# A change to a kernel

A Trainium2 kernel in raw Bass. Each change is traced through the code before it is run; then its result is given, and at the end why.

## The inputs

From the reference program:

~~~python
kernel_name = 'mk_perceiver_d1_seqx_r8_d3f6a2'
~~~

The reference program's inputs, by name, type and shape:

~~~text
x: float32 [1, 128, 512]
ctx_4096: float32 [1, 2048, 512]
mask_BxSxS2_ff0: float32 [1, 128, 2048]
L0_xattn_wq: float32 [512, 4096]
L0_xattn_wk: float32 [512, 1024]
L0_xattn_wv: float32 [512, 1024]
L0_xattn_wo: float32 [4096, 512]
L0_attn_in_proj_w: float32 [18560, 512]
L0_attn_conv_w: float32 [10240, 1, 4]
L0_attn_conv_b: float32 [10240]
L0_attn_dt_bias: float32 [128]
L0_attn_A_log: float32 [128]
L0_attn_D: float32 [128]
L0_attn_norm_weight: float32 [8192]
L0_attn_out_proj_w: float32 [512, 8192]
L0_ffn_weight_quantized: int32 [131072]
L0_ffn_weight_scales: float32 [512, 32]
L0_ffn_weight_zero_points: int32 [512, 32]
L0_ffn_bias: float32 [512]
~~~

## The kernel

This version passes the check below. Parts that the changes do not touch are left out, as marked.

~~~python
from contextlib import ExitStack
import numpy as np
import concourse.bass as bass
# ... lines 4 to 9 stand in the diff
X_AXIS = mybir.AxisListType.X
P = 128
DM = 512
KC = DM // P
SK = 2048
KB = SK // 512
KT = SK // P
G = 8
HG = 4
DH = 128
INTER = 8192
# ... lines 21 to 24 left out
MH = 128
# ... lines 26 to 29 left out
QG = 32
PAIRS = (slice(0, KC // 2), slice(KC // 2, KC))
# ... lines 32 to 37 stand in the diff
def at_least(eng, sem, count):
    if not isinstance(count, int) or count > 0:
        eng.wait_ge(sem, count)
def keep_wait_apart(eng):
    eng.nop(nofuse=True)
def build(nc, x, mask, ctx_t, rope_k_cos, rope_k_sin, rope_q_cos, rope_q_sin, wk, wv, wq, wo, w_dt, w_bc,
          w_hs, w_gate, w_out, conv_w, conv_b, dt_bias, a_log, d_skip, norm_w, q_packed, q_scale, q_zero,
          q_bias, out):
    with ExitStack() as whole:
        def sb(name, shape, dt=F32, scope=whole):
            return scope.enter_context(nc.sbuf_tensor(name, shape, dt))
# ... lines 49 to 56 left out
        ident = sb("ident", [P, P])
        ones = sb("ones", [P, P])
        ones_r = sb("ones_r", [P, P], F32R)
        ident_r = sb("ident_r", [P, P], F32R)
# ... lines 61 to 68 left out
        k_hi = sb("k_hi", [P, SK], F32R, attn)
        k_lo = sb("k_lo", [P, SK], F32R, attn)
        v_hi = sb("v_hi", [P, KT, DH], F32R, attn)
# ... lines 72 to 78 stand in the diff
        sb("rope_a_first", [P, 512], F32, third)
# ... lines 80 to 89 left out
        pt_hi = [pt_hi_01[:, 0, :], pt_hi_01[:, 1, :], pt_hi_2[:, :]]
        pt_lo = [pt_lo_01[:, 0, :], pt_lo_01[:, 1, :], pt_lo_2[:, :]]
# ... lines 92 to 97 left out
        wqo_raw = sb("wqo_raw", [P, KC, 512], F32, arriving)
# ... lines 99 to 104 left out
        cos_q = sb("cos_q", [P, DH // 2], F32, attn)
        sin_q = sb("sin_q", [P, DH // 2], F32, attn)
        block_max = sb("block_max", [P, HG, KB], F32, attn)
        neg_max = sb("neg_max", [P, HG], F32, attn)
        row_sum = sb("row_sum", [P, HG], F32, attn)
        inv_hi = sb("inv_hi", [P, HG], F32R, attn)
        inverse = sb("inverse", [P, HG], F32, attn)
# ... lines 112 to 118 left out
        output.close()
# ... lines 120 to 125 stand in the diff
        arriving = ExitStack()
        w_gate_sb = sb("w_gate_sb", [P, 2, KC, 512], F32, arriving)
        arriving.close()
# ... lines 129 to 131 left out
        w_dt_sb = sb("w_dt_sb", [P, KC, MH], F32, mam)
# ... lines 133 to 191 left out
        bank = [whole.enter_context(nc.psum_tensor(f"bank{i}", [P, 512], F32)) for i in range(8)]
        ring_a = bank[0:4]
        ring_b = bank[4:6]
        pv_bank, oq_bank = bank[6], bank[7]
        last_pv_bank = [pv_bank, ring_a[1]]
# ... lines 197 to 202 stand in the diff
        bc_bank = [bank[0], bank[2], bank[3], bank[4]]
# ... lines 204 to 207 left out
        def ygT_bank(t, c):
# ... lines 209 to 211 left out
                return bank[0]
# ... lines 213 to 236 stand in the diff
        block = whole.enter_context(nc.Block())
        @block.sync
        def _(sp):
            sp.dma_start(xres[:, :], x).then_inc(s["xres_ready"], 16)
            sp.dma_start(wk_raw[:, :, :], wk[0]).then_inc(s["wk_in"], 16)
            def load_context(b):
                sp.dma_start(ctx_raw[:, b, :, :], ctx_t[:, :, b * 512:(b + 1) * 512]).then_inc(ctx_in[b], 16)
            def load_rope_k(b):
                blk = slice(b * 512, (b + 1) * 512)
                sp.dma_start(cos_k[:, blk], rope_k_cos[:, blk]).then_inc(rope_k_in[b], 16)
                sp.dma_start(sin_k[:, blk], rope_k_sin[:, blk]).then_inc(rope_k_in[b], 16)
            for i, two in enumerate(PAIRS):
# ... lines 249 to 256 stand in the diff
            load_rope_k(1)
# ... lines 258 to 260 left out
            sp.dma_start(mask_sb[:, :], mask).then_inc(s["mask_in"], 16)
            sp.wait_ge(s["qproj_ready"], 1)
            sp.dma_start(wqo_raw[:, :, :], wq[1]).then_inc(s["wq_in"], 16)
            sp.wait_ge(s["kproj_ready"], KB)
# ... lines 265 to 281 stand in the diff
                sp.dma_start(decay[:, slot, :, :].rearrange("p h l -> p (h l)"),
                             decay_rows[c, :].partition_broadcast(P)).then_inc(decay_in[slot], 16)
            sp.wait_ge(s["vproj_ready"], KB * G)
            sp.dma_start(packed[:, :, :], q_packed).then_inc(s["dequant_in"], 16)
            sp.dma_start(scale_sb[:, :, :], q_scale).then_inc(s["dequant_in"], 16)
# ... lines 287 to 293 stand in the diff
            sp.dma_start(cb[:, :], conv_b).then_inc(s["small_in"], 16)
            sp.dma_start(nw[:, :], norm_w).then_inc(s["small_in"], 16)
# ... lines 296 to 299 left out
            sp.dma_start(bias_bc[:, :], q_bias.partition_broadcast(P)).then_inc(s["bias_in"], 16)
            sp.wait_ge(s["scores_ready"], HG * KB * G)
            for i in range(2):
                if i == 1:
                    sp.wait_ge(s["pv_ready"], G + 1)
                sp.dma_start(w_bc_sb[:, i, :, :], w_bc[2 + i]).then_inc(bc_in[i], 16)
            for i in range(2):
                sp.wait_ge(s["bc_mm"], i + 1)
                sp.dma_start(w_gate_sb[:, i, :, :], w_gate[i]).then_inc(gate_in[i], 16)
# ... lines 309 to 344 left out
        def _(pe):
            def pairs(dst, left_hi, left_lo, right_hi, right_lo, first, last):
                pe.matmul(dst, left_hi, right_hi, start=first, stop=False)
                pe.matmul(dst, left_hi, right_lo, start=False, stop=False)
                return pe.matmul(dst, left_lo, right_hi, start=False, stop=last)
# ... lines 350 to 361 left out
            def first_head(g):
                return isinstance(g, int) and g == 0
            def project_k_block(g, b):
                if b == 0:
                    pe.wait_ge(s["wk_lo_ready"], g + 1)
                if not first_head(g):
                    pe.wait_ge(s["scores_masked"], HG * KB * g - KB + b + 1)
                for c in range(KC):
                    if first_head(g):
                        pe.wait_ge(s["ctx_lo_ready"], 2 * b + c // 2 + 1 if b < 3 else 7)
                    last = pairs(ring_a[b][:, :], wk_hi[:, c, :], wk_lo[:, c, :],
                                 ctx_hi[:, c, b * 512:(b + 1) * 512], ctx_lo[:, c, b * 512:(b + 1) * 512],
                                 c == 0, c == KC - 1)
                last.then_inc(s["kproj_ready"], 1)
# ... lines 376 to 386 left out
            def transpose_q(g):
                pe.wait_ge(s["qrope_add"], g + 1)
                if not first_head(g):
                    pe.wait_ge(s["v_lo_ready"], KB * g - 1)
                for h in range(HG):
                    last = pe.transpose(ring_b[0][:, h * P:(h + 1) * P].bitcast(F32R),
                                        rope_a_r[:, 0, h * P:(h + 1) * P], ident_r[:, :])
                last.then_inc(s["qT_mm"], 1)
            def project_qk_and_first_v(g):
# ... lines 396 to 403 stand in the diff
                if b == 0:
                    pe.wait_ge(s["wv_lo_ready"], g + 1)
                if not first_head(g):
                    pe.wait_ge(s["krope_mul"], KB * g + b + 1)
                elif b == 2:
                    pe.wait_ge(s["krope_mul"], 1)
                elif b == 3:
                    pe.wait_ge(s["v_copied"], 1)
                dst = first_v_bank[b] if first_head(g) else ring_a[b]
                for c in range(KC):
                    last = pairs(dst[:, :], wv_hi[:, c, :], wv_lo[:, c, :],
                                 ctx_hi[:, c, b * 512:(b + 1) * 512], ctx_lo[:, c, b * 512:(b + 1) * 512],
                                 c == 0, c == KC - 1)
                last.then_inc(s["vproj_ready"], 1)
# ... lines 418 to 427 stand in the diff
                    dst = ring_b[b % 2][:, t * P:(t + 1) * P]
                    if first_head(g):
                        last = pe.transpose(dst, first_v[b][:, t * P:(t + 1) * P], ident[:, :])
# ... lines 431 to 433 left out
            def scores(g):
                pe.wait_ge(s["qT_lo_ready"], g + 1)
                for h in range(HG):
                    for b in range(KB):
                        j = KB * h + b
                        if h == 0:
                            if b < 2:
                                pe.wait_ge(s["xres_ready"], HG * g + 16 - HG + b + 1)
                            pe.wait_ge(s["k_lo_ready"], KB * g + b + 1)
                            pe.wait_ge(s["v_copied"], KB * g + b + 1)
                        else:
                            pe.wait_ge(s["scores_masked"], HG * KB * g + j - KB + 1)
                        pairs(ring_a[b][:, :], qT_hi[:, h, :], qT_lo[:, h, :], k_hi[:, b * 512:(b + 1) * 512],
# ... lines 447 to 483 stand in the diff
                    pe.wait_ge(s["probs_ready"], HG * (G - 1) + 2)
                    pe.wait_ge(s["v_lo_ready"], KB * G)
                elif u == HALF_STEPS:
                    pe.wait_ge(s["probs_ready"], HG * G - 1)
                    pe.wait_ge(s["last_exp"], KB)
                if u >= 2:
                    pe.wait_ge(s["pt_lo_ready"], KT * (G - 1) + u - 1)
# ... lines 491 to 495 left out
            def last_values(u):
                pair, step = u // HALF_STEPS, u % HALF_STEPS
# ... lines 498 to 502 left out
                if step == HALF_STEPS - 1:
                    last.then_inc(s["pv_ready"], 1)
            def last_project_out(pair, half):
                dst, cols = (oq_bank, bank[0])[half], HALVES[half]
                pe.wait_ge(s["attn_lo_ready"], G + pair)
                for h in (2 * pair, 2 * pair + 1):
# ... lines 509 to 515 stand in the diff
                        pe.wait_ge(s["scores_masked"], HG * KB * G - KB + 1)
# ... lines 517 to 523 stand in the diff
                        last_values(u - 2)
                last_values(KT - 2)
                pe.wait_ge(s["wo_lo_ready"], G)
# ... lines 527 to 532 left out
            def project_out(g):
                pe.wait_ge(s["wo_lo_ready"], g + 1)
                pe.wait_ge(s["attn_lo_ready"], g + 1)
                pe.wait_ge(s["inverse_ready"], g + 1)
                for h in range(HG):
# ... lines 538 to 544 stand in the diff
            project_q(0)
            project_k_block(0, 1)
            project_v_block(0, 0)
# ... lines 548 to 565 left out
            scores(G - 1)
            attend_last()
# ... lines 568 to 574 stand in the diff
            def project_transposed(dst, w, done):
# ... lines 576 to 603 left out
            def last_out(i, half):
# ... lines 605 to 608 left out
                if i == 0 and half == 0:
                    pe.wait_ge(s["out_added"], n)
                for t in range(4):
                    pe.wait_ge(s["ygT_lo_ready"], 4 * (2 * n + i) + t + 1)
# ... lines 613 to 619 stand in the diff
                at_least(pe, s["x_ready"], c)
                for t in range(4):
                    last = pe.transpose(bank[3][:, t * P:(t + 1) * P].bitcast(F32R), hsT_r[:, i, t, :], ident_r[:, :])
# ... lines 623 to 717 left out
            for dst, cols in zip((bank[5], bank[0]), HALVES):
# ... lines 719 to 722 left out
                last.then_inc(s["ffn_mm"], 1)
        @block.scalar
        def _(act):
            def wq_high(g):
                act.wait_ge(s["wq_in"], 16 * (g + 1))
                act.activation(wqo_hi[:, :, :], wqo_raw[:, :, :], ACT.Copy).then_inc(s["wq_hi_ready"], 1)
            def wo_high(g):
# ... lines 730 to 736 stand in the diff
                act.wait_ge(s["qT_mm"], g + 1)
                act.activation(qT_hi[:, :, :].rearrange("p h t -> p (h t)"), ring_b[0][:, :], ACT.Copy)\
# ... lines 739 to 743 left out
            def q_and_k_high(g):
                k_high(g, 0)
                q_high(g)
                k_high(g, 1)
# ... lines 748 to 756 stand in the diff
            def v_high(g, b):
                act.wait_ge(s["vT_mm"], KB * g + b + 1)
                act.activation(v_hi[:, 4 * b:4 * b + 4, :].rearrange("p t d -> p (t d)"), ring_b[b % 2][:, :],
                               ACT.Copy).then_inc(s["v_hi_ready"], 1)
            def v_rest(g):
                for b in range(KB - 1):
# ... lines 763 to 765 left out
                    if b + 2 < KB:
                        v_copy(g, b + 2)
            def last_exp_block(b):
# ... lines 769 to 803 stand in the diff
            act.wait_ge(first_ctx_in[0], 16)
# ... lines 805 to 837 left out
            act.activation(rope_b[:, 1, :], first_v_bank[KB - 1][:, :], ACT.Copy).then_inc(s["v_copied"], 1)
            v_high(0, 2)
# ... lines 840 to 860 stand in the diff
            act.wait_ge(s["dt_step"], 2)
            act.activation(dt_t[:, 1, :], dt_t[:, 0, :], ACT.Exp).then_inc(s["dt_act"], 1)
            act.wait_ge(s["dt_act"], 1)
            act.activation(dt_t[:, 2, :], dt_t[:, 1, :], ACT.Ln, bias=1.0).then_inc(s["dt_act"], 1)
            for i in range(BCC):
                act.wait_ge(s["bc_mm"], i + 1)
                for t in range(4):
                    tile = 4 * i + t
                    act.activation(bc_acc[:, tile, :], bc_bank[i][:, t * P:(t + 1) * P], ACT.Identity,
                                   bias=cb[:, INTER // P + tile:INTER // P + tile + 1],
                                   scale=cw[:, INTER // P + tile, 3:4]).then_inc(s["bc_tap"], 1)
# ... lines 872 to 893 left out
            def tap_step(n, i):
# ... lines 895 to 898 left out
                for t in range(4):
                    act.activation(conv[:, i, t, :], hs_bank(n, i)[:, t * P:(t + 1) * P], ACT.Identity,
                                   bias=cb[:, bass.ds(4 * c + t, 1)],
                                   scale=cw[:, bass.ds(4 * c + t, 1), 3:4].rearrange("p a b -> p (a b)"))\
# ... lines 903 to 910 left out
            def chunk_act(n, i, last_chunk):
# ... lines 912 to 941 left out
                for t in range(4):
                    act.activation((y_last_hi if last_chunk else y_gT_hi)[:, t, :], ygT_bank(t, c)[:, t * P:(t + 1) * P], ACT.Identity,
                                   scale=nw[:, bass.ds(4 * c + t, 1)]).then_inc(s["ygT_hi_ready"], 1)
# ... lines 945 to 971 left out
        def _(dve):
# ... lines 973 to 984 left out
            def k_rotate(g, b):
                blk, slot = slice(b * 512, (b + 1) * 512), (b + 1) % 2
                dve.wait_ge(s["kproj_ready"], KB * g + b + 1)
                if b == 0 and not (isinstance(g, int) and g == 0):
                    dve.wait_ge(s["k_lo_ready"], KB * g)
                    dve.wait_ge(s["vT_mm"], KB * g)
                if b == 1:
                    dve.wait_ge(s["qT_mm"], g + 1)
                if b >= 2:
                    dve.wait_ge(s["k_lo_ready"], KB * g + b - 1)
                dve.tensor_tensor(rope_a[:, slot, :], ring_a[b][:, :], cos_k[:, blk], ALU.mult)
                dve.tensor_tensor(rope_b[0:64, slot, :], ring_a[b][64:128, :], sin_k[64:128, blk], ALU.mult)
                dve.tensor_tensor(rope_b[64:128, slot, :], ring_a[b][0:64, :], sin_k[0:64, blk], ALU.mult)\
                    .then_inc(s["krope_mul"], 1)
                dve.wait_ge(s["krope_mul"], KB * g + b + 1)
                dve.tensor_tensor(rope_a[:, slot, :], rope_a[:, slot, :], rope_b[:, slot, :], ALU.add)\
                    .then_inc(s["krope_add"], 1)
            def q_rotate(g):
# ... lines 1003 to 1010 left out
                dve.tensor_tensor(qb[:, :, 1, :], q[:, :, 0, :], sin, ALU.mult).then_inc(s["qrope_mul"], 1)
# ... lines 1012 to 1014 left out
            def q_low(g):
                dve.wait_ge(s["qT_hi_ready"], g + 1)
# ... lines 1017 to 1028 stand in the diff
                dve.tensor_tensor(v_lo[:, 4 * b:4 * b + 4, :].rearrange("p t d -> p (t d)"), ring_b[b % 2][:, :],
                                  v_hi[:, 4 * b:4 * b + 4, :].rearrange("p t d -> p (t d)").bitcast(F32),
                                  ALU.subtract).then_inc(s["v_lo_ready"], 1)
            def row_max(g, h):
                dve.wait_ge(s["scores_masked"], HG * KB * g + KB * (h + 1))
                dve.tensor_reduce(neg_max[:, h:h + 1], block_max[:, h, :], X_AXIS, ALU.max, negate=True)\
                    .then_inc(s["neg_max_ready"], 1)
# ... lines 1036 to 1042 stand in the diff
                            out=probs[:, h, b * 512:(b + 1) * 512], in0=ring_a[b][:, :],
                            in1=mask_sb[:, b * 512:(b + 1) * 512], scale=1.0, scalar=LOWEST, op0=ALU.add, op1=ALU.max,
                            accum_out=block_max[:, h, b:b + 1]).then_inc(s["scores_masked"], 1)
# ... lines 1046 to 1064 left out
            def last_sums_step(t):
                if t == 2:
                    dve.wait_ge(s["probs_ready"], HG * G - 1)
                    last_invert(first_three, G)
                if t == 3:
                    last_split_inverse(first_three, 1)
                if t == 5:
                    last_diagonal(last_diag_hi, first_three, inv_sum)
                if t == 6:
                    dve.wait_ge(s["inv_lo_ready"], 1)
                    last_diagonal(last_diag_lo, first_three, inv_lo)
                if t == 8:
                    dve.wait_ge(s["last_exp"], KB)
                    dve.tensor_reduce(row_sum[:, fourth], block_max[:, HG - 1, :], X_AXIS, ALU.add)\
                        .then_inc(s["last_sum_ready"], 1)
                    dve.wait_ge(s["last_sum_ready"], 1)
                    last_invert(fourth, G + 1)
                if t == 9:
                    last_split_inverse(fourth, 2)
                if t == 10:
                    last_diagonal(last_diag_hi, fourth, inv_sum)
                    dve.wait_ge(s["inv_lo_ready"], 2)
                    last_diagonal(last_diag_lo, fourth, inv_lo).then_inc(s["diag_ready"], 1)
# ... lines 1088 to 1094 stand in the diff
                two = slice(2 * pair, 2 * pair + 2)
                dve.wait_ge(s["attn_hi_ready"], G + pair)
                dve.tensor_tensor(attn_lo[:, two, :].rearrange("p h t -> p (h t)"),
                                  probs[:, 1, 256 * pair:256 * (pair + 1)],
                                  attn_hi[:, two, :].rearrange("p h t -> p (h t)").bitcast(F32), ALU.subtract)\
                    .then_inc(s["attn_lo_ready"], 1)
            def inverse_sums(g):
                dve.wait_ge(s["probs_ready"], HG * (g + 1))
# ... lines 1103 to 1122 stand in the diff
                dve.scalar_tensor_tensor(xres[:, :], head_out_bank[h][:, :], inverse[:, h:h + 1], xres[:, :], ALU.mult,
                                         ALU.add).then_inc(s["xres_ready"], 1)
# ... lines 1125 to 1129 left out
            dve.wait_ge(s["xres_ready"], 16)
# ... lines 1131 to 1133 left out
            def ctx_low(b, i, pieces=slice(0, KC)):
                dve.wait_ge(s["ctx_hi_ready"], i)
                dve.tensor_tensor(ctx_lo[:, pieces, b * 512:(b + 1) * 512], ctx_raw[:, b, pieces, :],
# ... lines 1137 to 1143 stand in the diff
            dve.tensor_tensor(qx_lo[:, :, :].rearrange("p c t -> p (c t)"), oq_bank[:, :],
                              qx_hi[:, :, :].rearrange("p c t -> p (c t)").bitcast(F32), ALU.subtract)\
                .then_inc(s["qx_lo_ready"], 1)
            ctx_low(0, 2, PAIRS[1])
            for two, high, low in zip(PAIRS, ("first_wq_hi", "wq_hi_ready"), ("first_wq_lo", "wq_lo_ready")):
                dve.wait_ge(s[high], 1)
                dve.tensor_tensor(wqo_lo[:, two, :], wqo_raw[:, two, :], wqo_hi[:, two, :].bitcast(F32), ALU.subtract)\
# ... lines 1151 to 1157 stand in the diff
            first_k_rotate(0)
# ... lines 1159 to 1165 left out
            v_low(0, 2)
# ... lines 1167 to 1173 stand in the diff
                v_low(g + 1, 1)
# ... lines 1175 to 1178 left out
            def low_digits():
                dve.wait_ge(s["dequant_in"], 48)
# ... lines 1181 to 1185 left out
            def subtract_zeros(rows):
                dve.wait_ge(s["digits_ready"], 2)
                for o in rows:
                    dve.tensor_tensor(levels[:, o, :].rearrange("p (g k) -> p g k", g=QG),
                                      digits[:, o, :, :].rearrange("p (g k) two -> p g (k two)", g=QG),
# ... lines 1191 to 1209 stand in the diff
            dve.scalar_tensor_tensor(dt_t[:, 0, :], dt_x[:, :], -1.0, dt_x[:, :], ALU.mult, ALU.min)\
# ... lines 1211 to 1260 left out
            def scale_weights(rows):
                dve.wait_ge(s["digits_off"], KC)
                for o in rows:
                    last = dve.tensor_tensor(weights[:, o, :].rearrange("p (g k) -> p g k", g=QG),
# ... lines 1265 to 1356 left out
            scale_weights(range(KC // 2, KC))
# ... lines 1358 to 1364 stand in the diff
            dve.wait_ge(s["norm_stats"], 6)
            dve.bn_aggr(mean_var[:, :], stats[:, :, :].rearrange("p a b -> p (a b)")).then_inc(s["norm_agg"], 1)
            dve.wait_ge(s["norm_agg"], 3)
            dve.tensor_scalar(xn[:, :], xres[:, :], mean_var[:, 0:1], None, ALU.subtract).then_inc(s["xn_ready"], 1)
            dve.wait_ge(s["xn_ready"], 3)
            dve.wait_ge(s["bias_in"], 16)
            dve.tensor_tensor(xres[:, :], xres[:, :], bias_bc[:, :], ALU.add).then_inc(s["ffn_bias"], 1)
# ... lines 1372 to 1379 left out
        def _(pool):
# ... lines 1381 to 1403 left out
            def wqo_low(hi_ready, done, g):
                pool.wait_ge(hi_ready, g + 1)
                pool.tensor_tensor(wqo_lo[:, :, :], wqo_raw[:, :, :], wqo_hi[:, :, :].bitcast(F32), ALU.subtract)\
                    .then_inc(done, 1)
# ... lines 1408 to 1418 stand in the diff
            k_low(0)
            with pool.Fori(1, G) as g:
# ... lines 1421 to 1541 left out
~~~

## The check

Each version is built for the chip and then run in the instruction-level simulator with its race detector on. The run must end, and the outputs must be finite and agree with the reference within bounds. A version can fail by a data race, a semaphore race, a deadlock, NaN or inf, wrong values, a read of memory that it has not written, or a refusal by the build. The simulator fills memory that was never written with NaN and refuses most reads of bytes that still belong to an earlier tile.

## Change 1, to the kernel above

~~~diff
--- before.py
+++ after.py
@@ -4,6 +4,7 @@
 from concourse import mybir
 F32 = mybir.dt.float32
 F32R = mybir.dt.float32r
+F16 = mybir.dt.float16
 I32 = mybir.dt.int32
 ALU = mybir.AluOpType
 ACT = mybir.ActivationFunctionType
@@ -32,6 +33,7 @@
 HALF_STEPS = KT // 2
 HALVES = (slice(0, DM // 2), slice(DM // 2, DM))
 EPS = 1e-5
+HALF_SCALE = 2.0 ** 15
 LOWEST = -3.4028234663852886e38
 SUM_STEPS = (1, 3)
 LAST_SPREAD = 12
@@ -72,7 +74,13 @@
         v_lo = sb("v_lo", [P, KT, DH], F32R, attn)
         cos_k = sb("cos_k", [P, SK], F32, attn)
         sin_k = sb("sin_k", [P, SK], F32, attn)
+        under_mask = ExitStack()
+        high_23 = sb("high_23", [P, 2, SK], F16, under_mask)
+        under_mask.close()
         mask_sb = sb("mask_sb", [P, SK], F32, attn)
+        under_parts = ExitStack()
+        high_01 = sb("high_01", [P, 2, SK], F16, under_parts)
+        under_parts.close()
         pt_hi_01 = sb("pt_hi_01", [P, 2, 512], F32R, attn)
         pt_lo_01 = sb("pt_lo_01", [P, 2, 512], F32R, attn)
         third = ExitStack()
@@ -120,6 +128,9 @@
         turned = ExitStack()
         probs_r = sb("probs_r", [P, HG, SK], F32R, turned)
         turned.close()
+        in_halves = ExitStack()
+        halves = sb("halves", [P, HG, 2, SK], F16, in_halves)
+        in_halves.close()
         probs = sb("probs", [P, HG, SK], F32, attn)
         attn.close()
         mam = ExitStack()
@@ -197,6 +208,7 @@
         last_diag_hi, last_diag_lo = wk_hi[:, :, :], wk_lo[:, :, :]
         first_v_bank = [bank[6], oq_bank, ring_a[0], bank[6]]
         first_v = [ctx_raw[:, b, 0, :] for b in range(KB - 1)]
+        high_half = [high_01[:, 0, :], high_01[:, 1, :], high_23[:, 0, :], high_23[:, 1, :]]
         head_out_bank = [ring_a[0], ring_a[1], pv_bank, oq_bank]
         inv_sum, inv_lo = oq_bank[:, 0:HG], oq_bank[:, HG:2 * HG]
         dt_bank = bank[1]
@@ -213,24 +225,25 @@
             return bank[3] if isinstance(c, int) and c == CH - 1 and t >= 2 else bank[4]
         def hs_bank(n, i):
             return bank[6] if isinstance(n, int) and n == 0 and i == 1 else bank[0]
-        names = """consts_ready ones_r_ready ident_r_ready mask_in tables_in bias_in wk_in wv_in
+        names = """consts_ready rounded_ready mask_in bias_in wk_in wv_in
             wq_in wo_in out_stored xres_half_added norm_stats norm_agg norm_eps norm_rstd xn_ready xnT_mm xnT_ready
             qx_hi_ready qx_lo_ready first_wq_hi first_wq_lo wq_hi_ready wq_lo_ready wo_hi_ready wo_lo_ready
             attn_hi_ready attn_lo_ready ctx_hi_ready ctx_lo_ready wk_hi_ready wk_lo_ready wv_hi_ready wv_lo_ready
             kproj_ready krope_mul krope_add k_hi_ready k_lo_ready qproj_ready qrope_mul qrope_add qT_mm qT_hi_ready
             qT_lo_ready vproj_ready v_copied vT_mm v_hi_ready v_lo_ready scores_ready scores_masked neg_max_ready
-            probs_ready pT_mm pt_hi_ready pt_lo_ready pv_ready inv_sum_ready inv_hi_ready inv_lo_ready diag_ready
-            bcast_mm bcast_ready attn_out_ready oproj_ready xres_ready small_in dequant_in dt_in gate_in0 gate_in1
+            probs_ready high_half_ready low_half_ready turned_high pv_step pT_mm pt_hi_ready pt_lo_ready pv_ready inv_sum_ready inv_hi_ready inv_lo_ready diag_ready
+            bcast_mm bcast_ready attn_out_ready oproj_ready xres_ready small_in dequant_in gate_in0 gate_in1
             hs_in0 hs_in1 bc_in0 bc_in1 wout_in0 wout_in1 dt_mm dt_step dt_act neg_a first_step_zero second_hs_copied tap_product a_dt_ready bc_mm bc_tap bc_tap_added bc_conv
             bc_act_ready aT_mm step_decay_ready decay_rows_stored decay_in0 decay_in1 same_step_ready scan_ready g_mm
             digits_ready digits_off weights_ready wT_mm wT_ready hs_mm hs_tap hs_conv hs_act hsT_mm x_ready m_ready
             gate_mm gate_act y_mm y_sum y_gated square_ready xnT_hi_ready xnT_lo_ready gate_hi_ready gate_lo_ready
             first_gate_lo wout_hi_ready wout_lo_ready ygT_mm ygT_hi_ready ygT_lo_ready out_mm ms_sum
-            ms_eps_ready scale_ready out_added ffn_mm ffn_bias ffn_added o_half_mm out_half_mm last_exp last_gate_lo
+            ms_eps_ready scale_ready out_added ffn_mm ffn_bias ffn_added half_mm last_exp last_gate_lo
             last_sum_ready inverse_ready""".split()
         s = {n: whole.enter_context(nc.semaphore(n)) for n in names}
         first_ctx_in = [whole.enter_context(nc.semaphore(f"first_ctx_in{i}")) for i in range(2)]
-        ctx_in = [whole.enter_context(nc.semaphore(f"ctx_in{b}")) for b in range(KB)]
+        ctx_in = [None] + [whole.enter_context(nc.semaphore(f"ctx_in{b}")) for b in range(1, KB)]
+        turned_low = [whole.enter_context(nc.semaphore(f"turned_low{i}")) for i in range(2)]
         rope_k_in = [whole.enter_context(nc.semaphore(f"rope_k_in{b}")) for b in range(KB)]
         gate_in, hs_in, bc_in, wout_in, decay_in = ([s[f"{n}{i}"] for i in range(2)]
                                                     for n in ("gate_in", "hs_in", "bc_in", "wout_in", "decay_in"))
@@ -249,8 +262,8 @@
                 sp.dma_start(ctx_raw[:, 0, two, :], ctx_t[:, two, 0:512]).then_inc(first_ctx_in[i], 16)
             sp.dma_start(wqo_raw[:, :, :], wq[0]).then_inc(s["wq_in"], 16)
             load_context(1)
-            sp.dma_start(cos_q[:, :], rope_q_cos).then_inc(s["tables_in"], 16)
-            sp.dma_start(sin_q[:, :], rope_q_sin).then_inc(s["tables_in"], 16)
+            sp.dma_start(cos_q[:, :], rope_q_cos).then_inc(rope_k_in[0], 16)
+            sp.dma_start(sin_q[:, :], rope_q_sin).then_inc(rope_k_in[0], 16)
             load_rope_k(0)
             sp.dma_start(wv_raw[:, :, :], wv[0]).then_inc(s["wv_in"], 16)
             load_context(2)
@@ -265,17 +278,41 @@
             sp.dma_start(wk_raw[:, :, :], wk[1]).then_inc(s["wk_in"], 16)
             sp.wait_ge(s["vproj_ready"], KB)
             sp.dma_start(wv_raw[:, :, :], wv[1]).then_inc(s["wv_in"], 16)
+            def turn_low(g, h):
+                sp.wait_ge(s["low_half_ready"], HG * g + h + 1)
+                sp.dma_start_transpose(halves[:, h, 1, :].rearrange("p (t q) -> p t q", q=P), halves[:, h, 0, :])\
+                    .then_inc(turned_low[h % 2], 16)
+            def turn_high(g, h):
+                sp.wait_ge(turned_low[h % 2], 32 * g + 16 * (h // 2 + 1))
+                sp.dma_start_transpose(halves[:, h, 0, :].rearrange("p (t q) -> p t q", q=P), high_half[h])\
+                    .then_inc(s["turned_high"], 16)
+            def reload_mask(g):
+                sp.wait_ge(s["turned_high"], 16 * HG * (g + 1))
+                sp.dma_start(mask_sb[:, :], mask).then_inc(s["mask_in"], 16)
+            def turn_first_heads(g):
+                turn_low(g, 0)
+                turn_low(g, 1)
+                sp.wait_ge(s["qproj_ready"], g + 2)
+                sp.dma_start(wqo_raw[:, :, :], wo[g]).then_inc(s["wo_in"], 16)
+                turn_high(g, 0)
+                turn_high(g, 1)
+                turn_low(g, 2)
+                turn_high(g, 2)
+            def turn_last_head(g):
+                turn_low(g, 3)
+                turn_high(g, 3)
+                reload_mask(g)
             with sp.Fori(2, G) as g:
-                sp.wait_ge(s["qproj_ready"], g)
-                sp.dma_start(wqo_raw[:, :, :], wo[g - 2]).then_inc(s["wo_in"], 16)
+                turn_first_heads(g - 2)
                 sp.wait_ge(s["kproj_ready"], KB * g)
                 sp.dma_start(wk_raw[:, :, :], wk[g]).then_inc(s["wk_in"], 16)
+                turn_last_head(g - 2)
                 sp.wait_ge(s["vproj_ready"], KB * g)
                 sp.dma_start(wv_raw[:, :, :], wv[g]).then_inc(s["wv_in"], 16)
                 sp.wait_ge(s["oproj_ready"], HG * (g - 1))
                 sp.dma_start(wqo_raw[:, :, :], wq[g]).then_inc(s["wq_in"], 16)
-            sp.wait_ge(s["qproj_ready"], G)
-            sp.dma_start(wqo_raw[:, :, :], wo[G - 2]).then_inc(s["wo_in"], 16)
+            turn_first_heads(G - 2)
+            turn_last_head(G - 2)
             sp.wait_ge(s["oproj_ready"], HG * (G - 1))
             sp.dma_start(wqo_raw[:, :, :], wo[G - 1]).then_inc(s["wo_in"], 16)
             def load_decay(c, slot):
@@ -287,7 +324,7 @@
             sp.dma_start(zero_sb[:, :, :], q_zero).then_inc(s["dequant_in"], 16)
             for i in range(2):
                 sp.dma_start(w_gate_sb[:, i, :, :], w_bc[i]).then_inc(gate_in[i], 16)
-            sp.dma_start(w_dt_sb[:, :, :], w_dt).then_inc(s["dt_in"], 16)
+            sp.dma_start(w_dt_sb[:, :, :], w_dt).then_inc(s["small_in"], 16)
             for dst, src in ((dtb_bc, dt_bias), (alog_bc, a_log), (d_bc, d_skip)):
                 sp.dma_start(dst[:, :], src.partition_broadcast(P)).then_inc(s["small_in"], 16)
             sp.dma_start(cw[:, :, :], conv_w).then_inc(s["small_in"], 16)
@@ -396,8 +433,8 @@
                 project_k_block(g, 0)
                 project_q(g)
                 project_k_block(g, 1)
+                project_k_block(g, 2)
                 transpose_q(g)
-                project_k_block(g, 2)
                 project_k_block(g, 3)
                 project_v_block(g, 0)
             def project_v_block(g, b):
@@ -418,10 +455,7 @@
             def transpose_v_block(g, b):
                 pe.wait_ge(s["v_copied"], KB * g + b + 1)
                 if b == 0:
-                    if first_head(g):
-                        pe.wait_ge(s["qT_lo_ready"], 1)
-                    else:
-                        pe.wait_ge(s["pt_lo_ready"], KT * g)
+                    pe.wait_ge(s["qT_lo_ready"], g + 1)
                 if b >= 2:
                     pe.wait_ge(s["v_lo_ready"], KB * g + b - 1)
                 for t in range(4):
@@ -447,37 +481,19 @@
                               k_lo[:, b * 512:(b + 1) * 512], True, True).then_inc(s["scores_ready"], 1)
                     if h == 0:
                         transpose_v_block(g, KB - 1)
-            def transpose_probs(g, t):
-                if t == 0:
-                    pe.wait_ge(s["probs_ready"], HG * (g + 1))
-                    pe.wait_ge(s["v_lo_ready"], KB * (g + 1))
-                else:
-                    if t >= 2:
-                        pe.wait_ge(s["pt_lo_ready"], KT * g + t - 1)
-                for h in range(HG):
-                    last = pe.transpose(ring_b[(t + 1) % 2][:, h * P:(h + 1) * P].bitcast(F32R),
-                                        probs_r[:, h, t * P:(t + 1) * P], ident_r[:, :])
-                last.then_inc(s["pT_mm"], 1)
             def spread_inverse_sums(hi, lo):
                 pe.matmul(oq_bank[:, :].rearrange("p (h t) -> p h t", h=HG), ones_r[:, :], hi, start=True, stop=False)
                 pe.matmul(oq_bank[:, :].rearrange("p (h t) -> p h t", h=HG), ones_r[:, :], lo, start=False, stop=True)\
                     .then_inc(s["bcast_mm"], 1)
             def attend(g):
-                for t in range(KT + 2):
-                    if t == 1:
-                        pe.wait_ge(s["qT_lo_ready"], g + 2)
-                    if t == 2:
-                        project_v_block(g + 1, 1)
-                    if t < KT:
-                        transpose_probs(g, t)
-                    if t == KT + 1:
-                        project_v_block(g + 1, 2)
-                    if t >= 2:
-                        j = t - 2
-                        pe.wait_ge(s["pt_lo_ready"], KT * g + j + 1)
-                        last = pairs(pv_bank[:, :], v_hi[:, j, :], v_lo[:, j, :], pt_hi[j % 3], pt_lo[j % 3],
-                                     j == 0, j == KT - 1)
-                last.then_inc(s["pv_ready"], 1)
+                project_v_block(g + 1, 1)
+                project_v_block(g + 1, 2)
+                pe.wait_ge(s["v_lo_ready"], KB * (g + 1))
+                for t in range(KT):
+                    pe.wait_ge(s["pt_hi_ready"], KT * g + t + 1)
+                    pe.wait_ge(s["pt_lo_ready"], KT * g + t + 1)
+                    pairs(pv_bank[:, :], v_hi[:, t, :], v_lo[:, t, :], pt_hi[t % 3], pt_lo[t % 3], t == 0, t == KT - 1)\
+                        .then_inc(s["pv_step"], 1)
             def last_transpose(u):
                 pair, tile = u // HALF_STEPS, 2 * (u % HALF_STEPS)
                 if u == 0:
@@ -509,7 +525,7 @@
                     last = pairs(dst[:, 0:DM // 2], attn_hi[:, h, :], attn_lo[:, h, :], wqo_hi[:, h, cols],
                                  wqo_lo[:, h, cols], h == 0, h == HG - 1)
                 if pair == 1:
-                    last.then_inc(s["o_half_mm"], 1)
+                    last.then_inc(s["half_mm"], 1)
             def attend_last():
                 for u in range(KT):
                     if u == 2:
@@ -517,7 +533,7 @@
                         turn_identity(16, ring_a[0])
                     last_transpose(u)
                     if u == LAST_SPREAD:
-                        pe.wait_ge(s["ones_r_ready"], 1)
+                        pe.wait_ge(s["rounded_ready"], 1)
                         pe.wait_ge(s["diag_ready"], 1)
                         spread_inverse_sums(last_diag_hi, last_diag_lo)
                     if u >= 2:
@@ -538,7 +554,7 @@
                     pairs(head_out_bank[h][:, :], attn_hi[:, h, :], attn_lo[:, h, :], wqo_hi[:, h, :],
                           wqo_lo[:, h, :], True, True).then_inc(s["oproj_ready"], 1)
             pe.wait_ge(s["consts_ready"], 3)
-            pe.wait_ge(s["ident_r_ready"], 1)
+            pe.wait_ge(s["rounded_ready"], 2)
             transpose_norm(1)
             turn_identity(14, bank[4])
             project_k_block(0, 0)
@@ -568,7 +584,7 @@
             transpose_norm(2)
             turn_identity(6, bank[4])
             pe.wait_ge(s["xnT_ready"], 1)
-            pe.wait_ge(s["dt_in"], 16)
+            pe.wait_ge(s["small_in"], 112)
             for c in range(KC):
                 last = pe.matmul(dt_bank[:, 0:MH], xnT[:, c, :], w_dt_sb[:, c, :], start=c == 0, stop=c == KC - 1)
             last.then_inc(s["dt_mm"], 1)
@@ -613,7 +629,7 @@
                     last = pairs(dst[:, 0:DM // 2], hi[:, t, :], lo[:, t, :], w_out_hi[:, i, t, cols],
                                  w_out_lo[:, i, t, cols], i == 0 and t == 0, i == 1 and t == 3)
                 if i == 1:
-                    last.then_inc(s["out_half_mm"], 1)
+                    last.then_inc(s["half_mm"], 1)
             def transpose_hs(n, i):
                 c = 2 * n + i
                 pe.wait_ge(s["hs_act"], c + 1)
@@ -730,7 +746,7 @@
                 act.wait_ge(s["wo_in"], 16 * (g + 1))
                 act.activation(wqo_hi[:, :, :], wqo_raw[:, :, :], ACT.Copy).then_inc(s["wo_hi_ready"], 1)
             def attn_high(g):
-                act.wait_ge(s["pv_ready"], g + 1)
+                act.wait_ge(s["pv_step"], KT * (g + 1))
                 act.activation(attn_hi[:, :, :].rearrange("p h t -> p (h t)"), pv_bank[:, :], ACT.Copy)\
                     .then_inc(s["attn_hi_ready"], 1)
             def q_high(g):
@@ -748,9 +764,36 @@
                 wo_high(g - 1)
                 k_high(g, 2)
                 k_high(g, 3)
+            def exps_and_halves(g):
+                for h in range(HG):
+                    act.wait_ge(s["neg_max_ready"], HG * g + h + 1)
+                    act.activation(probs[:, h, :], probs[:, h, :], ACT.Exp, bias=neg_max[:, h:h + 1],
+                                   accum_out=row_sum[:, h:h + 1]).then_inc(s["probs_ready"], 1)
+                    act.wait_ge(s["probs_ready"], HG * g + h + 1)
+                    if h == 2:
+                        act.wait_ge(s["scores_masked"], HG * KB * (g + 1))
+                    act.activation(high_half[h], probs[:, h, :], ACT.Copy, scale=HALF_SCALE)\
+                        .then_inc(s["high_half_ready"], 1)
+            def turned_high_parts(g):
+                for t in range(KT):
+                    if t == 0:
+                        act.wait_ge(s["turned_high"], 16 * HG * (g + 1))
+                    if t == 2:
+                        act.wait_ge(s["k_lo_ready"], KB * (g + 2))
+                    if t >= 3:
+                        act.wait_ge(s["pv_step"], KT * g + t - 2)
+                    act.activation(pt_hi[t % 3].rearrange("p (h q) -> p h q", h=HG), halves[:, :, 0, t * P:(t + 1) * P],
+                                   ACT.Copy).then_inc(s["pt_hi_ready"], 1)
+                    if t == SUM_STEPS[1]:
+                        act.wait_ge(s["inv_sum_ready"], g + 1)
+                        act.activation(inverse[:, :], inv_sum, ACT.Copy, scale=1.0 / HALF_SCALE)\
+                            .then_inc(s["inverse_ready"], 1)
+                v_copy(g + 1, 1)
             def v_copy(g, b):
                 act.wait_ge(s["vproj_ready"], KB * g + max(b, 2 * (b % 2)) + 1)
                 act.wait_ge(s["krope_add"], KB * g + KB)
+                if b == 1:
+                    act.wait_ge(s["pv_step"], KT * g - 1)
                 if b >= 2:
                     act.wait_ge(s["vT_mm"], KB * g + b - 1)
                 act.activation(rope_b[:, b % 2, :], ring_a[b][:, :], ACT.Copy).then_inc(s["v_copied"], 1)
@@ -769,35 +812,30 @@
                 h, blk = HG - 1, slice(b * 512, (b + 1) * 512)
                 act.activation(probs[:, h, blk], probs[:, h, blk], ACT.Exp, bias=neg_max[:, h:h + 1],
                                accum_out=block_max[:, h, b:b + 1]).then_inc(s["last_exp"], 1)
-            def exps(g, last_head):
-                for h in range(HG - last_head):
-                    act.wait_ge(s["neg_max_ready"], HG * g + h + 1)
+            def last_exps():
+                for h in range(HG - 1):
+                    act.wait_ge(s["neg_max_ready"], HG * (G - 1) + h + 1)
                     act.activation(probs[:, h, :], probs[:, h, :], ACT.Exp, bias=neg_max[:, h:h + 1],
                                    accum_out=row_sum[:, h:h + 1]).then_inc(s["probs_ready"], 1)
             def last_attn_high(pair):
                 act.wait_ge(s["attn_out_ready"], pair + 1)
                 act.activation(attn_hi[:, 2 * pair:2 * pair + 2, :].rearrange("p h t -> p (h t)"),
                                probs[:, 1, 256 * pair:256 * (pair + 1)], ACT.Copy).then_inc(s["attn_hi_ready"], 1)
-            def pt_high(g, last_head):
-                for t in range(KT):
-                    if t == 2:
-                        act.wait_ge(s["k_lo_ready"], KB * (g + (1 if last_head else 2)))
-                    if last_head and t % 2 == 1 and t // 2 < KB:
-                        if t == 1:
+            def last_pt_high():
+                for u in range(KT):
+                    if u == 2:
+                        act.wait_ge(s["k_lo_ready"], KB * G)
+                    if u % 2 == 1 and u // 2 < KB:
+                        if u == 1:
                             act.wait_ge(s["neg_max_ready"], HG * G)
-                        last_exp_block(t // 2)
-                    act.wait_ge(s["pT_mm"], KT * g + t + 1)
-                    act.activation(pt_hi[t % 3], ring_b[(t + 1) % 2][:, :], ACT.Copy).then_inc(s["pt_hi_ready"], 1)
-                    if not last_head and t == SUM_STEPS[1]:
-                        act.wait_ge(s["inv_sum_ready"], g + 1)
-                        act.activation(inverse[:, :], inv_sum, ACT.Copy).then_inc(s["inverse_ready"], 1)
-                    if last_head and t == LAST_SPREAD:
+                        last_exp_block(u // 2)
+                    act.wait_ge(s["pT_mm"], u + 1)
+                    act.activation(pt_hi[u % 3], ring_b[(u + 1) % 2][:, :], ACT.Copy).then_inc(s["pt_hi_ready"], 1)
+                    if u == LAST_SPREAD:
                         act.wait_ge(s["bcast_mm"], 1)
                         act.activation(probs[:, 2, 0:512], oq_bank[:, :], ACT.Copy).then_inc(s["bcast_ready"], 1)
-                    if last_head and t == KT - 2:
+                    if u == KT - 2:
                         last_attn_high(0)
-                if not last_head:
-                    v_copy(g + 1, 1)
             def ctx_high(b, pieces=slice(0, KC)):
                 act.activation(ctx_hi[:, pieces, b * 512:(b + 1) * 512], ctx_raw[:, b, pieces, :], ACT.Copy)\
                     .then_inc(s["ctx_hi_ready"], 1)
@@ -840,21 +878,21 @@
             with act.Fori(0, G - 1) as g:
                 v_high(g, KB - 1)
                 wq_high(g + 1)
-                exps(g, False)
+                exps_and_halves(g)
                 q_and_k_high(g + 1)
                 v_copy(g + 1, 0)
-                pt_high(g, False)
+                turned_high_parts(g)
                 v_rest(g + 1)
             v_high(G - 1, KB - 1)
-            exps(G - 1, True)
-            pt_high(G - 1, True)
+            last_exps()
+            last_pt_high()
             last_attn_high(1)
             act.wait_ge(s["xnT_mm"], 2)
             act.activation(xnT[:, :, :].rearrange("p c t -> p (c t)"), oq_bank[:, :], ACT.Copy)\
                 .then_inc(s["xnT_ready"], 1)
             act.wait_ge(s["xnT_ready"], 1)
             act.activation(xnT_hi[:, :, :], xnT[:, :, :], ACT.Copy).then_inc(s["xnT_hi_ready"], 1)
-            act.wait_ge(s["small_in"], 96)
+            act.wait_ge(s["small_in"], 112)
             act.activation(alog_bc[:, :], alog_bc[:, :], ACT.Exp).then_inc(s["neg_a"], 1)
             act.activation(same_step_bank[:, :].rearrange("p (h l) -> p h l", h=4),
                            ident[:, :].unsqueeze(1).broadcast_to([P, 4, P]), ACT.Copy).then_inc(s["same_step_ready"], 1)
@@ -1017,12 +1055,20 @@
                 dve.tensor_tensor(qT_lo[:, :, :].rearrange("p h t -> p (h t)"), ring_b[0][:, :],
                                   qT_hi[:, :, :].rearrange("p h t -> p (h t)").bitcast(F32), ALU.subtract)\
                     .then_inc(s["qT_lo_ready"], 1)
+            def low_half(g, h):
+                dve.wait_ge(s["high_half_ready"], HG * g + h + 1)
+                dve.scalar_tensor_tensor(halves[:, h, 0, :], probs[:, h, :], HALF_SCALE, high_half[h], ALU.mult,
+                                         ALU.subtract).then_inc(s["low_half_ready"], 1)
             def q_and_k(g):
+                low_half(g - 1, 0)
+                low_half(g - 1, 1)
                 k_rotate(g, 0)
                 q_rotate(g)
+                low_half(g - 1, 2)
                 k_rotate(g, 1)
+                low_half(g - 1, 3)
+                k_rotate(g, 2)
                 q_low(g)
-                k_rotate(g, 2)
                 k_rotate(g, 3)
             def v_low(g, b):
                 dve.wait_ge(s["v_hi_ready"], KB * g + b + 1)
@@ -1036,7 +1082,7 @@
             def mask_scores(g):
                 for h in range(HG):
                     for b in range(KB):
-                        dve.wait_ge(s["mask_in"], 16)
+                        dve.wait_ge(s["mask_in"], 16 * (g + 1))
                         dve.wait_ge(s["scores_ready"], HG * KB * g + KB * h + b + 1)
                         keep_wait_apart(dve)
                         dve.tensor_tensor_reduce(
@@ -1088,7 +1134,7 @@
             def last_scale_out(pair):
                 two = slice(256 * pair, 256 * (pair + 1))
                 dve.wait_ge(s["bcast_ready"], 1)
-                dve.wait_ge(s["pv_ready"], G + pair)
+                dve.wait_ge(s["pv_ready"], 1 + pair)
                 dve.tensor_tensor(probs[:, 1, two], last_pv_bank[pair][:, 0:DM // 2], probs[:, 2, two], ALU.mult)\
                     .then_inc(s["attn_out_ready"], 1)
             def last_attn_low(pair):
@@ -1103,20 +1149,28 @@
                 if not (isinstance(g, int) and g == 0):
                     dve.wait_ge(s["qT_mm"], g + 2)
                 dve.reciprocal(inv_sum, row_sum[:, :]).then_inc(s["inv_sum_ready"], 1)
-            def pt_low(g, last_head):
+            def turned_low_parts(g):
                 for t in range(KT):
-                    dve.wait_ge(s["pt_hi_ready"], KT * g + t + 1)
+                    if t == 0:
+                        for low in turned_low:
+                            dve.wait_ge(low, 32 * (g + 1))
+                        dve.wait_ge(s["turned_high"], 16 * HG * (g + 1))
+                    if t >= 3:
+                        dve.wait_ge(s["pv_step"], KT * g + t - 2)
+                    dve.tensor_copy(pt_lo[t % 3].rearrange("p (h q) -> p h q", h=HG), halves[:, :, 1, t * P:(t + 1) * P])\
+                        .then_inc(s["pt_lo_ready"], 1)
+                    if t == SUM_STEPS[0]:
+                        inverse_sums(g)
+            def last_pt_low():
+                for t in range(KT):
+                    dve.wait_ge(s["pt_hi_ready"], KT * (G - 1) + t + 1)
                     dve.tensor_tensor(pt_lo[t % 3], ring_b[(t + 1) % 2][:, :], pt_hi[t % 3].bitcast(F32), ALU.subtract)\
                         .then_inc(s["pt_lo_ready"], 1)
-                    if last_head:
-                        last_sums_step(t)
-                        if t == KT - 3:
-                            last_scale_out(0)
-                        if t == KT - 2:
-                            last_attn_low(0)
-                        continue
-                    if t == SUM_STEPS[0]:
-                        inverse_sums(g)
+                    last_sums_step(t)
+                    if t == KT - 3:
+                        last_scale_out(0)
+                    if t == KT - 2:
+                        last_attn_low(0)
             def add_head(g, h):
                 dve.wait_ge(s["oproj_ready"], HG * g + h + 1)
                 dve.wait_ge(s["xres_ready"], 16 + HG * g + h)
@@ -1137,7 +1191,7 @@
                                   ctx_hi[:, pieces, b * 512:(b + 1) * 512].bitcast(F32), ALU.subtract)\
                     .then_inc(s["ctx_lo_ready"], 1)
             def first_k_rotate(b):
-                dve.wait_ge(rope_k_in[b], 32)
+                dve.wait_ge(rope_k_in[b], 64 if b == 0 else 32)
                 k_rotate(0, b)
             ctx_low(0, 1, PAIRS[0])
             dve.wait_ge(s["qx_hi_ready"], 1)
@@ -1151,7 +1205,7 @@
                     .then_inc(s[low], 1)
             ctx_low(1, 3, PAIRS[0])
             ctx_low(1, 4, PAIRS[1])
-            dve.wait_ge(s["tables_in"], 32)
+            dve.wait_ge(rope_k_in[0], 64)
             q_rotate(0)
             ctx_low(2, 5, PAIRS[0])
             ctx_low(2, 6, PAIRS[1])
@@ -1167,7 +1221,7 @@
             with dve.Fori(0, G - 1) as g:
                 mask_scores(g)
                 q_and_k(g + 1)
-                pt_low(g, False)
+                turned_low_parts(g)
                 attn_low(g)
                 v_low(g + 1, 0)
                 add_head(g, 0)
@@ -1191,19 +1245,19 @@
                                       zero_sb[:, o, :].unsqueeze(2).broadcast_to([P, QG, DM // QG]), ALU.subtract)\
                         .then_inc(s["digits_off"], 1)
             mask_scores(G - 1)
-            pt_low(G - 1, True)
+            last_pt_low()
             last_scale_out(1)
             last_attn_low(1)
             for half, src in enumerate((oq_bank, bank[0])):
                 cols = HALVES[half]
-                dve.wait_ge(s["o_half_mm"], half + 1)
+                dve.wait_ge(s["half_mm"], half + 1)
                 dve.tensor_tensor(xres[:, cols], xres[:, cols], src[:, 0:DM // 2], ALU.add)\
                     .then_inc(s["xres_half_added"], 1)
                 half_stats(2, half)
             layer_norm(2, low_digits)
             high_digits()
             subtract_zeros(range(KC))
-            dve.wait_ge(s["small_in"], 96)
+            dve.wait_ge(s["small_in"], 112)
             dve.wait_ge(s["dt_mm"], 1)
             dve.tensor_tensor(dt_x[:, :], dt_bank[:, 0:MH], dtb_bc[:, :], ALU.add).then_inc(s["dt_step"], 1)
             dve.wait_ge(s["dt_step"], 1)
@@ -1358,7 +1412,7 @@
             dve.wait_ge(s["scale_ready"], CH // 2)
             for half, src in enumerate((bank[6], bank[0])):
                 cols = HALVES[half]
-                dve.wait_ge(s["out_half_mm"], half + 1)
+                dve.wait_ge(s["half_mm"], half + 3)
                 dve.scalar_tensor_tensor(xres[:, cols], src[:, 0:DM // 2], group_scale[:, 0:1], xres[:, cols],
                                          ALU.mult, ALU.add).then_inc(s["xres_half_added"], 1)
                 half_stats(3, half)
@@ -1408,11 +1462,11 @@
             pool.memset(half_neg[:, :], -0.5).then_inc(s["consts_ready"], 1)
             pool.memset(ones[:, :], 1.0).then_inc(s["consts_ready"], 1)
             pool.wait_ge(s["consts_ready"], 2)
-            pool.tensor_copy(ones_r[:, :], ones[:, :]).then_inc(s["ones_r_ready"], 1)
+            pool.tensor_copy(ones_r[:, :], ones[:, :]).then_inc(s["rounded_ready"], 1)
             pool.affine_select(out=ident[:, :], in_=ones[:, :], compare_op=ALU.is_equal, fill=0.0, base=0,
                                pattern=[[-1, P]], channel_multiplier=1).then_inc(s["consts_ready"], 1)
             pool.wait_ge(s["consts_ready"], 3)
-            pool.tensor_copy(ident_r[:, :], ident[:, :]).then_inc(s["ident_r_ready"], 1)
+            pool.tensor_copy(ident_r[:, :], ident[:, :]).then_inc(s["rounded_ready"], 1)
             norm_scale(1)
             split_wk(0)
             split_wv(0)
~~~

### Trace

1. Hunks in order.
 - Constants: F16 and HALF_SCALE = 2^15.
 - SBUF: high_23 shares bytes with mask_sb, high_01 with pt_hi_01 and pt_lo_01, halves with probs. The list high_half names four rows.
 - Semaphores: tables_in, dt_in, ones_r_ready, ident_r_ready, o_half_mm and out_half_mm are merged away. high_half_ready, low_half_ready, turned_high, pv_step and turned_low[0..1] are new. ctx_in[0] becomes None.
 - SP: the cos_q/sin_q loads count on rope_k_in[0]. turn_low, turn_high and reload_mask enter the loop. w_dt counts on small_in.
 - PE: transpose_q goes behind k block 2, transpose_probs is removed, and attend reads parts and increments pv_step instead of pv_ready.
 - ACT: exps_and_halves, turned_high_parts, last_exps, last_pt_high, and a wait in v_copy.
 - DVE: low_half, turned_low_parts, last_pt_low, the mask_in count, the last_scale_out count, half_mm counts.
 - Pool: both rounded copies increment rounded_ready.

2. Do the merged counts agree? small_in gets w_dt, three broadcasts, cw, conv_b and norm_w: 7 × 16 = 112, and the printed waits say 112. rope_k_in[0] gets four loads, 64, and both DVE waits say 64. half_mm gets two from the attention output (waits 1, 2) and then two from last_out (waits 3, 4). rounded_ready: PE waits for 2 at the start, so the later wait for 1 is already met. These agree.

3. Do the overlays fit in bytes per partition? high_23 is 2·2048·2 = 8192, and mask_sb is 2048·4 = 8192. high_01 is 8192, and pt_hi_01 plus pt_lo_01 are 4096 + 4096. halves has 8192 bytes per head, as does probs. No growth comes from these.

4. Can high_half[2] overwrite mask_sb while DVE reads it? ACT at h == 2 waits for `scores_masked` HG*KB*(g+1), 16 for g = 0, which is every mask read. For reloading, SP waits for `turned_high` 64·(g+1), so all four transposes have read their sources. DVE then waits for `mask_in` 16·(g+1): g = 0 needs 16 (first load), g = 1 needs 32 (reload 0), g = 7 needs 128, which is the first load plus the reloads for g = 0..6. `turn_last_head(G - 2)` supplies the seventh.

5. Can high_half[0] of group g+1 overwrite parts PE still reads? ACT waits for neg_max_ready of g+1, which needs scores(g+1), which PE issues after attend(g). The Trainium skill's TensorE page states that matmuls complete in program order. In the other direction, ACT and DVE both wait for turned_high 64·(g+1) at t = 0 before writing the parts. Closed by those waits.

6. low_half reads probs[:, h, :] as fp32 and writes fp16 to the first 4096 bytes of the same head. Element i is written at byte 2i and read at byte 4i, so an ascending pass writes behind its reads. The VectorE page's warning on overlap concerns the two-port modes, for single-source ops, and this instruction has two tensor sources. An exp of at most 1 scaled by 2^15 is at most 32768, inside fp16. The two parts carry about 22 bits, and `scale=1.0 / HALF_SCALE` on inverse removes the factor. Neither values nor range raise a fault here.

7. Transposes: turn_low(g, h) waits for low_half_ready, reads halves[:, h, 0, :] and writes halves[:, h, 1, :], whose fp32 bytes low_half has finished with. turn_high waits for turned_low[h % 2] at 32g + 16(h//2 + 1). For g = 0: h = 0 needs 16, h = 1 needs 16 on the other semaphore, h = 2 needs 32, h = 3 needs 32. Heads 0 and 1 in flight together use different semaphores, and turn_low 2 is issued only after turn_high 0 passed its wait. All transposes are issued from SP, one stream; fp16, 128 partitions, SBUF destination are legal in the DMA page's table.

8. Removed wait: the old v_copy(g+1, 1) was held by vproj_ready of block 2, projected at t = KT + 1. The blocks now run before the loop; the new wait `pv_step` KT*g - 1 gives, for g+1 = 1, 15, so step 14 (slot 14 % 3 = 2) is finished. The slot waits `KT * g + t - 2` for t = 3 give 1, the step that read slot 0. At t = 15 they give 13, step 12, slot 0. Correct. The addresses of pt_hi_2 and pt_lo_2 are in left-out lines, so whether DVE needs its own k_lo_ready wait at t = 2 cannot be settled from print.

9. Does the new order block in q_and_k? DVE k_rotate(g, 1) waits for qT_mm g+1. PE reaches transpose_q after k block 2, whose wait is on scores_masked, already complete. k_rotate(g, 2) needs k_lo_ready of block 0, produced by ACT and Pool without q_low. SP's wo load waits for qproj_ready g+2 after low halves 0 and 1, which DVE issues before q_rotate. No cycle there.

10. Who counts on pv_ready? In the passing code, attend ends with `last.then_inc(s["pv_ready"], 1)` for g = 0..6, giving 7, and last_values adds one at step 7 of each of two pairs: 8 and 9. That matches the old DVE waits G + pair = 8, 9. After the change, attend increments only pv_step, so pv_ready is 1 after pair 0 and 2 after pair 1. DVE was adapted to `1 + pair`, and ACT's attn_high to `pv_step` KT*(g+1).

11. Is any other waiter left? The SP stream contains, outside every hunk:
 `if i == 1: sp.wait_ge(s["pv_ready"], G + 1)`
 before the load `w_bc_sb[:, i, :, :], w_bc[2 + i]` into bc_in[1]. G + 1 is 9. The new total is 2. The only printed increment is `if step == HALF_STEPS - 1: last.then_inc(s["pv_ready"], 1)`, and the old sum 7 + 2 = 9 leaves no room for an unseen one. SP can never pass this line.

12. Consequence: SP stops at i = 1. The gate loads after it, into w_gate_sb with bc_mm waits, and all later loads in the SP queue, are never issued. bc_in[1] stays short, so the B/C projections needing that slot cannot run. The final result is never reached.

13. Weighing: merged counts, overlays, slot reuse and mask reloading hold in the printed lines. The t = 2 question of step 8 is open but only possible. The SP wait for 9 against a reachable 2 is certain on every schedule. The forecast is a hang after the attention phase, with SP at pv_ready >= 9.

Verdict before the run: it deadlocks (chance of passing: 3 in 100).

### Result

The version deadlocked.

~~~text
DeadlockException: Deadlock detected!
simulate(): machine quiescent with 66 timeline(s) still parked — deadlock:
  core 0 I-1319: parked on SemWait { wait: SyncWait { sync_type: semaphore, id: 177, ant_name: Some("bc_in1"), wait_mode: sem_ge_imm, wait_value: Some(16), wait_reg: None }, receive_overhead_ns: 29 }
  core 0 I-192: parked on SemWait { wait: SyncWait { sync_type: semaphore, id: 160, ant_name: Some("pv_ready"), wait_mode: sem_ge_imm, wait_value: Some(9), wait_reg: None }, receive_overhead_ns: 0 }
  core 0 I-2177: parked on SemWait { wait: SyncWait { sync_type: semaphore, id: 172, ant_name: Some("gate_in0"), wait_mode: sem_ge_imm, wait_value: Some(32), wait_reg: None }, receive_overhead_ns: 8 }
[cut]
~~~

## Trying a fix

Step 11 found this fault. I-192 is parked on `pv_ready` for 9, the `G + 1` before the load `w_bc[2 + i]`, while steps 7 and 10 leave a total of 2. The parked waits for `bc_in1` 16 and `gate_in0` 32 follow from it. Both pairs done now reads 2.

~~~diff
--- before.py
+++ after.py
@@ -339,5 +339,5 @@
             for i in range(2):
                 if i == 1:
-                    sp.wait_ge(s["pv_ready"], G + 1)
+                    sp.wait_ge(s["pv_ready"], 2)
                 sp.dma_start(w_bc_sb[:, i, :, :], w_bc[2 + i]).then_inc(bc_in[i], 16)
             for i in range(2):
~~~

The old count 9 was seven groups plus both last pairs, so 2 names the same event and keeps the second B/C load behind the last value matmul. SP then issues the gate loads that the parked waits need. The DVE waits already use `1 + pair`. The remaining risk is a left-out waiter on a merged semaphore, or a fault after attention that the stop hid; the merged counts in print agree. Chance of passing: 85 in 100.

The patched version passed the check.

The run confirms that with the count 2 the check passes; the patched version was not run on a chip. The patch cures the fault: 2 marks the event that 9 marked, and it gives up no overlap and no part of the change. The cause cites "steps 7 and 10"; step 7 concerns the transposes, and step 10 alone gives the total. The forecast's "the gate loads that the parked waits need" fits `gate_in0` only; `bc_in1` needs the second `w_bc_sb` load.

## Why change 1 failed

A wait for at least a count passes only once the increments of its semaphore add up to that count; the code's counts decide this case. Before the change, the seven increments at the end of `attend` and the two in `last_values` met `G + 1` exactly. The Trainium skill's page on debugging hangs lists unsatisfiable semaphore waits as a cause of kernel hangs, so a chip would hang too (not run).

The trace in hindsight. The forecast was right. Steps 10 and 11 decided it, and both hold; the parked waits bear out step 12's unissued loads. Step 8 left one doubt, whether DVE needs its own `k_lo_ready` wait at t = 2, because the addresses of `pt_hi_2` and `pt_lo_2` are in left-out lines. The patched version adds no such wait and passed, so the check finds no fault there.

To carry over. When a change adds or removes increments of a semaphore, search every engine's stream, including lines outside the diff, for waits on that semaphore, and compare each with the new count at the event it should mark.
